# A change to a kernel

A Trainium2 kernel in raw Bass. Each change is traced through the code before it is run; then its result is given, and at the end why.

## The inputs

From the reference program:

~~~python
kernel_name = 'mk_vit_tower_cls_d2_tok_img1024_r4_af2195'
~~~

The reference program's inputs, by name, type and shape:

~~~text
x: float32 [32, 3, 96, 96]
cls_tok: float32 [1, 1, 256]
L0_tok_W: float32 [768, 256]
L0_tok_b: float32 [256]
L0_attn_Wq: float32 [256, 256]
L0_attn_bq: float32 [256]
L0_attn_Wk: float32 [256, 256]
L0_attn_bk: float32 [256]
L0_attn_Wv: float32 [256, 256]
L0_attn_bv: float32 [256]
L0_attn_dist_emb: float32 [511, 16]
L0_attn_Wo: float32 [256, 256]
L0_attn_bo: float32 [256]
L0_attn_ln_gamma: float32 [256]
L0_attn_ln_beta: float32 [256]
L0_ffn_ln1_g: float32 [256]
L0_ffn_ln1_b: float32 [256]
L0_ffn_ln2_g: float32 [256]
L0_ffn_ln2_b: float32 [256]
L0_ffn_Wq: float32 [256, 256]
L0_ffn_bq: float32 [256]
L0_ffn_Wk: float32 [256, 256]
L0_ffn_bk: float32 [256]
L0_ffn_Wv: float32 [256, 256]
L0_ffn_bv: float32 [256]
L0_ffn_Wo: float32 [256, 256]
L0_ffn_bo: float32 [256]
L0_ffn_Wr: float32 [256, 8]
L0_ffn_br: float32 [8]
L0_ffn_e_w1: float32 [8, 256, 1024]
L0_ffn_e_b1: float32 [8, 1024]
L0_ffn_e_w2: float32 [8, 1024, 256]
L0_ffn_e_b2: float32 [8, 256]
L1_attn_Wq: float32 [256, 256]
L1_attn_bq: float32 [256]
L1_attn_Wk: float32 [256, 256]
L1_attn_bk: float32 [256]
L1_attn_Wv: float32 [256, 256]
L1_attn_bv: float32 [256]
L1_attn_Wo: float32 [256, 256]
L1_attn_bo: float32 [256]
L1_attn_m: float32 [16]
L1_ffn_qw: float32 [256, 256]
L1_ffn_qb: float32 [256]
L1_ffn_kw: float32 [256, 64]
L1_ffn_kb: float32 [64]
L1_ffn_vw: float32 [256, 64]
L1_ffn_vb: float32 [64]
L1_ffn_ow: float32 [256, 256]
L1_ffn_ob: float32 [256]
L1_ffn_gate_w: float32 [256, 8]
L1_ffn_w1: float32 [8, 256, 512]
L1_ffn_w2: float32 [8, 512, 256]
L1_ffn_norm1_w: float32 [256]
L1_ffn_norm2_w: float32 [256]
~~~

## The kernel

This version passes the check below. Parts that the changes do not touch are left out, as marked.

~~~python
from contextlib import ExitStack
import numpy as np
import concourse.bass as bass
from concourse import mybir
F32 = mybir.dt.float32
I32, U32 = mybir.dt.int32, mybir.dt.uint32
ALU = mybir.AluOpType
ACT = mybir.ActivationFunctionType
AX = mybir.AxisListType
IMAGES, PER = 32, 3
GROUPS = -(-IMAGES // PER)
PATCH, SIDE = 16, 6
# ... lines 13 to 20 stand in the diff
CT = E // 128
HC = HEADS // CT
PK = 3 * PATCH * PATCH // 128
HALVES = 2
HQ = HC // HALVES
# ... lines 26 to 41 stand in the diff
STEPS = -(-IMAGES * SEQ // STEP)
BUFS = 2
# ... lines 44 to 53 left out
COLS = ["a_bq", "a_bk", "a_bv", "f_g1", "f_b1", "f_g2", "f_b2", "f_bq", "f_bk", "f_bv",
        "g_qb", "g_kb", "g_vb", "l_m"]
MATS = ["a_Wq", "a_Wk", "a_Wv", "a_Wo", "f_Wq", "f_Wk", "f_Wv", "f_Wo", "l_Wq", "l_Wk", "l_Wv",
        "l_Wo", "g_Wq", "g_Wk", "g_Wv", "g_Wo"]
def build_tower(nc, A):
    ctx = ExitStack()
    with ctx:
        def sb(name, shape, dtype=F32):
            return ctx.enter_context(nc.sbuf_tensor("sb_" + name, shape, dtype))
        def sem(name):
            return ctx.enter_context(nc.semaphore(name))
        banks8 = ctx.enter_context(nc.psum_tensor("banks", [128, 8, 512], F32))
# ... lines 66 to 73 stand in the diff
        of_image = of_image_all[0:TOK]
        same_head = sb("same_head", [128, 128])
        before_all = sb("before", [PAD, TOK])
        before = before_all[0:TOK, :]
# ... lines 78 to 89 left out
        cols = sb("cols", [128, len(COLS), CT])
        mats = sb("mats", [128, len(MATS), CT, E])
# ... lines 92 to 99 stand in the diff
        br0 = br0_all[0:TOK, :]
# ... lines 101 to 105 left out
        def col(name, c):
            return cols[:, COLS.index(name), c:c + 1]
        def mat(name, c, lo=0, hi=E):
            return mats[:, MATS.index(name), c, lo:hi]
# ... lines 110 to 118 left out
        top8, chosen, exped, gate, position, wide, left = (
            sb(n, [TOK, GROUPS, EXPERTS]) for n in ("top8", "chosen", "exped", "gate", "position", "wide", "left"))
        score, first = (sb(n, [TOK, GROUPS, EXPERTS]) for n in ("score", "first"))
# ... lines 122 to 146 left out
        XS_dram = [nc.dram_tensor(f"XS_dram{i}", [EXPERTS * SLOTS[i], E], F32, kind="Internal").ap() for i in range(2)]
        SPARE_dram = nc.dram_tensor("SPARE_dram", [TILE, E], F32, kind="Internal").ap()
        rel_scratch = {n: nc.dram_tensor("scratch_" + n, [PAD, REL * HEADS], F32, kind="Internal").ap()
                       for n in ("q", "k")}
# ... lines 151 to 179 stand in the diff
                    L["work2_pad"] = sb(f"{tag}_{n}", [PAD, E])
# ... lines 181 to 189 stand in the diff
            return L
# ... lines 191 to 199 stand in the diff
        count_psum = bank[1][0:TOK, 368:368 + EXPERTS]
        logits1_psum = bank[7][0:TOK, 480:480 + EXPERTS]
        s_zeroed = sem("s_zeroed")
# ... lines 203 to 209 left out
        qe = qe_all[0:TOK]
# ... lines 211 to 215 left out
        ln.update(xin=a1["xin"], hold=a1["hold"], xT=a1["xT"], q=a1["vB"][0:TOK], qT=a1["qT"], cT=a1["cT"],
                           sq=a1["sc"][:, 0:2 * E].rearrange("p (i e) -> p i e", i=2),
                           km=kb_flat[0:TOK, 0:PER * E].rearrange("p (j e) -> p j e", j=PER),
                           kv=kb_flat[:, PER * E:2 * PER * E].rearrange("p (c j d) -> p c j d", c=CT, j=PER))
        for n, shape in dict(ss=[TOK, 2, HEADS], ri=[TOK, 2, HEADS], st=[TOK, 6], mv=[TOK, 2],
                             va=[TOK, 1], rs=[TOK, 1]).items():
# ... lines 222 to 233 left out
        s_qe_psum = sem("s_qe_psum")
        s_qe = sem("s_qe")
# ... lines 236 to 277 left out
        s_both = [[sem(f"s_both{k}{i}") for i in range(len(of))] for k, of in enumerate((SPANS, ENDS))]
        fin = dict(ms=sb("fin_ms", [TOK, GROUPS]), rs=sb("fin_rs", [TOK, GROUPS]))
        A_MATS, F_MATS = 4, 8
        rows_in = A["rows"].rearrange("r e -> (r e)").partition_broadcast(128)
# ... lines 282 to 290 stand in the diff
                      (same_head[:], A["c_same_head"]), (before_all[:], A["c_before"]), (rev8_all[:], A["c_rev8"]),
                      (slot_base_all[:], A["c_slot_base"]), (real_all[:], A["c_real"]), (fulls[:], A["c_fulls"]),
# ... lines 293 to 302 left out
        def carry_pe(free):
            nc.tensor.matmul(free[0:1, 0:1], ident[:, 0:1], ident[:, 0:1], start=True, stop=True)
        def after(eng, done, count, most=GROUPS):
            if not isinstance(count, int):
                eng.wait_ge(done, count)
            elif count > 0:
                eng.wait_ge(done, min(count, most))
# ... lines 310 to 313 left out
        def is_first(t):
            return isinstance(t, int) and t == 0
# ... lines 316 to 357 left out
        def load_expert(eng, M, e, b, done):
            up, down = (A["e_w1"], A["e_w2"]) if M is m0 else (A["g_w1"], A["g_w2"])
            for dst, src in ((w_up[b][:, 0:CT * M["width"]], up), (w_dn[b][:, 0:M["nf"] * E], down)):
                eng.dma_start(dst, src[bass.ds(e, 1)].rearrange("o p n -> p (o n)")).then_inc(done, 16)
            if M is m0:
                eng.dma_start(b_up[b][:], A["eb1"][bass.ds(e, 1)].rearrange("o p n -> p (o n)")).then_inc(done, 16)
# ... lines 364 to 366 left out
        def _(sp):
            def load(pairs, done):
# ... lines 369 to 385 stand in the diff
                if f3:
# ... lines 387 to 390 left out
            def next_patches(n):
                sp.wait_ge(s_tok, n + 1)
                at = bass.ds(n + 1, 1)
                sp.dma_start(patches_flat, A["xT"][at].rearrange("o p k t -> p (o k t)")).then_inc(s_patch, 16)
# ... lines 395 to 481 left out
        def _(pe):
# ... lines 483 to 491 left out
                    last = nc.tensor.transpose(L["in_psum"][:, c * TOK:(c + 1) * TOK], L["xin"][:, c * 128:(c + 1) * 128],
                                               ident[0:TOK, 0:TOK])
# ... lines 494 to 503 left out
            def project_once(L, n, p):
                for c in range(CT):
# ... lines 506 to 516 stand in the diff
                for c in range(CT):
# ... lines 518 to 526 stand in the diff
                last.then_inc(L["s_s_psum"], 1)
# ... lines 528 to 559 stand in the diff
                for c in range(CT):
                    last = nc.tensor.matmul(L["o_psum"][0:TOK, 0:E], L["cT"][:, c, :], mat(f"{p}_Wo", c),
                                            start=(c == 0), stop=(c == CT - 1))
# ... lines 563 to 598 stand in the diff
                    last = nc.tensor.transpose(dst[:, c * TOK:(c + 1) * TOK], src[:, c * 128:(c + 1) * 128],
                                               ident[0:TOK, 0:TOK])
                last.then_inc(s_psum, 1)
# ... lines 602 to 607 left out
            def rank(M, last=False):
# ... lines 609 to 619 left out
                else:
                    flat = chosen[:].rearrange("p g e -> p (g e)")
                    nc.tensor.matmul(dst, before[:, :], flat[:, 0:EARLY * EXPERTS], start=True, stop=False,
                                     skip_group_check=True)
# ... lines 624 to 630 left out
                router(psum[0:TOK, 480:480 + EXPERTS], n, s_nT, nT, wr0, s_log)
# ... lines 632 to 640 stand in the diff
                    embed(n)
# ... lines 642 to 651 left out
                if f4:
# ... lines 653 to 678 stand in the diff
# ... lines 679 to 692 left out
# ... lines 693 to 699 stand in the diff
# ... lines 700 to 708 left out
            hold_clock(bank[3], 1)
# ... lines 710 to 716 stand in the diff
# ... lines 717 to 814 left out
                        last = nc.tensor.matmul(dst, ln["xT"][:, c, :], mat(f"l_W{w}", c),
                                                start=(c == 0), stop=(c == CT - 1))
# ... lines 817 to 836 left out
                        last = nc.tensor.matmul(ln["cT_psum"][:, at:at + SEQ], ln["kv"][:, c, j, :],
                                                ln["qT"][:, c, j * SEQ:(j + 1) * SEQ], start=True, stop=True)
# ... lines 839 to 842 left out
                    last = nc.tensor.matmul(ln["o_psum"][0:TOK, 0:E], ln["cT"][:, c, :], mat("l_Wo", c),
                                            start=(c == 0), stop=(c == CT - 1))
# ... lines 845 to 857 left out
            def second_layer(n, cos_next=True, cos=True, gqa=True, routed=True):
# ... lines 859 to 876 left out
                if cos_next:
# ... lines 878 to 885 stand in the diff
                    output(a3, m, "g")
# ... lines 887 to 902 left out
# ... lines 903 to 909 stand in the diff
# ... lines 910 to 915 left out
        def _(act):
            def copy_in(L, n):
# ... lines 918 to 928 stand in the diff
                for c in range(CT):
                    last = nc.scalar.activation(L["xT"][:, c, :], src[:, c * TOK:(c + 1) * TOK], ACT.Identity,
                                                bias=col(p + "_b1", c), scale=col(p + "_g1", c))
# ... lines 932 to 945 stand in the diff
            def queries_keys(L, n, bq, bk):
                act.wait_ge(L["s_qk_psum"], L["at"] + n + 1)
                for c in range(CT):
                    nc.scalar.activation(L["kT"][:, c, :], L["k_psum"][:, c * TOK:(c + 1) * TOK], ACT.Identity,
                                         bias=col(bk, c)).then_inc(L["s_kT"], 1)
# ... lines 951 to 961 left out
            def spread_queries(L, n):
                act.wait_ge(L["s_qT"], n + 1)
                nc.scalar.activation(own_rows(L), L["qT"][:].rearrange("p c (j k) -> p c j k", k=SEQ), ACT.Copy)\
# ... lines 965 to 1004 stand in the diff
                    last = nc.scalar.activation(nT[:, c, :], psum[:, c * TOK:(c + 1) * TOK], ACT.Identity,
                                                bias=col("f_b2", c), scale=col("f_g2", c))
                last.then_inc(s_nT, 1)
                rows_kept(a2, n, n)
            def rows_kept(L, n, at):
                act.wait_ge(L["s_in2"], L["at"] + n + 1)
                nc.scalar.activation(of_group(SRC, n), L["work2"][:], ACT.Copy).then_inc(s_copied, 1)
# ... lines 1012 to 1030 left out
            def first_layer(n, r0=True, r1=True, f3=True, f4=True, zeros=None):
                if zeros is not None:
# ... lines 1033 to 1041 stand in the diff
                if f3:
# ... lines 1043 to 1045 left out
                if r1:
# ... lines 1047 to 1069 stand in the diff
            first_layer(0, r1=False, f3=False, f4=False)
# ... lines 1071 to 1075 left out
            first_layer(GROUPS, r0=False)
# ... lines 1077 to 1083 stand in the diff
            normed_T(m - 1, router0_psum[1])
# ... lines 1085 to 1091 stand in the diff
            def walked():
# ... lines 1093 to 1141 left out
            def sigmoid_exps(last=False):
                lo, hi = (EARLY, GROUPS) if last else (0, EARLY)
                act.wait_ge(s_glg, 1 + hi)
                nc.scalar.activation(exped[:, lo:hi, :], lg[:, lo:hi, :], ACT.Exp, scale=-1.0).then_inc(m1["s_exp"], 1)
            def second_layer(n, cos_next=True, cos=True, gqa=True, routed=True):
# ... lines 1147 to 1150 left out
                    cos_4(n)
# ... lines 1152 to 1167 stand in the diff
                    cos_inverse(n + 1)
# ... lines 1169 to 1180 left out
# ... lines 1181 to 1187 stand in the diff
# ... lines 1188 to 1197 left out
        def _(dve):
# ... lines 1199 to 1226 left out
            def keys(L, n):
                for c in range(CT):
                    dve.wait_ge(L["s_kT"], CT * (L["at"] + n) + c + 1)
                    nc.vector.tensor_tensor(
                        L["kB"][:, c], L["kT"][:, c, :, None].to_broadcast([128, TOK, HQ]),
                        head_of_row[:, None, :].to_broadcast([128, TOK, HQ]), ALU.mult).then_inc(L["s_kB"], 1)
            def values(L, n):
                dve.wait_ge(L["s_v_psum"], L["at"] + n + 1)
# ... lines 1235 to 1242 stand in the diff
                dve.wait_ge(L["s_s_psum"], n + 1)
                s = banks8[0:TOK, L["first"]:L["first"] + HALVES, 0:SEQ * HC].rearrange("p g (k h) -> p g k h", h=HC)
                o = L["sc"][:].rearrange("p (g k h) -> p g k h", g=HALVES, h=HC)
                mx = L["mx"][:].rearrange("p (g h) -> p g h", h=HC)
                link0(nc.vector.tensor_tensor(o, s, extra, ALU.add))
                link0(nc.vector.tensor_reduce(mx, o.rearrange("p g k h -> p g h k"), AX.X, ALU.max))
                nc.vector.tensor_tensor(o, o, mx[:, :, None, :].to_broadcast([TOK, HALVES, SEQ, HC]), ALU.subtract)\
                    .then_inc(L["s_shifted"], 1)
            distance_scores = relb[:, 0, :].rearrange("p (k g h) -> p g k h", g=HALVES, h=HC)
# ... lines 1252 to 1262 stand in the diff
                dve.wait_ge(a1["s_o_psum"], n + 1)
# ... lines 1264 to 1282 left out
            def shift1(n):
# ... lines 1284 to 1286 left out
                mx = a3["mx"][:].rearrange("p (g h) -> p g h", h=HC)
                link1(nc.vector.tensor_reduce(mx, s.rearrange("p g k h -> p g h k"), AX.X, ALU.max))
                nc.vector.tensor_tensor(o, s, mx[:, :, None, :].to_broadcast([TOK, HALVES, SEQ, HC]), ALU.subtract)\
# ... lines 1290 to 1296 stand in the diff
                    .then_inc(a3["s_probs"], 1)
# ... lines 1298 to 1659 left out
                nc.vector.tensor_tensor(of_group(H, n), ln["o_psum"][0:TOK, 0:E], ln["hold"][:], ALU.add).then_inc(ln["s_done"], 1)
# ... lines 1661 to 1752 left out
        def _(pool):
# ... lines 1754 to 1835 left out
            def get_back(n, first=False):
# ... lines 1837 to 1839 left out
                nc.gpsimd.tensor_copy(slot_get[:], slot[:, bass.ds(n * EXPERTS, 2)]).then_inc(s_slot_get, 1)
# ... lines 1841 to 1845 left out
# ... lines 1846 to 1853 stand in the diff
# ... lines 1854 to 1885 left out
# ... lines 1886 to 1891 stand in the diff
# ... lines 1892 to 1985 left out
def _layout(i):
# ... lines 1987 to 1998 left out
# ... lines 1999 to 2012 stand in the diff
# ... lines 2013 to 2015 left out
    cols = {f"{p}_b{w}": i[f"{l}_b{w}"] for p, l in (("a", "L0_attn"), ("f", "L0_ffn")) for w in "qkv"}
# ... lines 2017 to 2032 stand in the diff
    a["eb2"] = i["L0_ffn_e_b2"]
    for n, w in (("e_w1", "L0_ffn_e_w1"), ("e_w2", "L0_ffn_e_w2"), ("g_w1", "L1_ffn_w1"), ("g_w2", "L1_ffn_w2")):
        w = i[w]
        a[n] = w.reshape(EXPERTS, w.shape[1] // 128, 128, -1).transpose(0, 2, 1, 3).reshape(EXPERTS, 128, -1)
# ... lines 2037 to 2043 stand in the diff
    a["c_before"] = (t[:, None] < t[:TOK]).astype(f)
# ... lines 2045 to 2057 left out
    A = {n: nc.dram_tensor("in_" + n, v.shape, mybir.dt.from_np(v.dtype), kind="ExternalInput").ap()
         for n, v in arrays.items()}
# ... lines 2060 to 2064 left out
~~~

## The check

Each version is built for the chip and then run in the instruction-level simulator with its race detector on. The run must end, and the outputs must be finite and agree with the reference within bounds. A version can fail by a data race, a semaphore race, a deadlock, NaN or inf, wrong values, a read of memory that it has not written, or a refusal by the build. The simulator fills memory that was never written with NaN and refuses most reads of bytes that still belong to an earlier tile. The race detector takes semaphore waits and drains, with what follows from them, as order. Queue order serves between TensorE's matmuls and transposes, except in the row-tile case below; on another engine it does not order a compute instruction's write after an earlier compute instruction's read, whatever the distance. It also counts as data races, when nothing orders them, two engines on one PSUM bank and 32-partition quadrant, reads included; two matmuls from different row tiles of one tiling mode into one bank and quadrant; and two Pool instructions in which different Q7 cores both read or both write the same 16 partitions, the cores being counted from each operand's start partition. A wait on an engine's compute instruction covers its earlier compute instructions. Most reads of SBUF or PSUM bytes last written under another tensor's name are refused, padding included.

## Change 1, to the kernel above

~~~diff
--- before.py
+++ after.py
@@ -13,8 +13,6 @@
 SEQ = SIDE * SIDE + 1
 TOK = PER * SEQ
 PAD = -(-TOK // 16) * 16
-COL = 64
-PAIR = COL + SEQ
 CUT = SEQ // 16 * 16
 WHOLE = TOK // 16 * 16
 E, HEADS, HD = 256, 16, 16
@@ -26,16 +24,21 @@
 ROWS64 = 128 // HALVES
 HS = SEQ * HEADS
 REL = 2 * SEQ - 1
-REL_CUTS = (0, 37, 73)
-HPC = 3
-CHUNKS = -(-HEADS // HPC)
+QUARTERS = 4
+ROWS32 = 128 // QUARTERS
+H32 = ROWS32 // HD
+HPC = 2
+PITCH = 48
+CK = HPC * PITCH
+CHUNKS = HEADS // HPC
+V_ROWS = 128
 EXPERTS = 8
 F0, F1 = 1024, 512
 CAPACITY = int(1.25 * IMAGES * SEQ * 2 / EXPERTS)
 LAST_REAL = (IMAGES - (GROUPS - 1) * PER) * SEQ
 TILE = 128
 PARTS = 3
-V_MOVES = 16 * (PER + 1)
+V_MOVES = 16 * (1 + HPC)
 CHUNK = PARTS * TILE
 WIDE = 2
 STEP = WIDE * TILE
@@ -66,8 +69,8 @@
         bank = [banks8[:, i, :] for i in range(8)]
         ident = sb("ident", [128, 128])
         head_of_row = sb("head_of_row", [128, HQ])
-        third_of_head_all = sb("third_of_head", [PAD, HEADS])
-        third_of_head = third_of_head_all[0:TOK]
+        half_of_head_all = sb("half_of_head", [PAD, HEADS])
+        half_of_head = half_of_head_all[0:CK]
         causal_all = sb("causal", [PAD, SEQ])
         causal = causal_all[0:TOK]
         of_image_all = sb("of_image", [PAD, PER])
@@ -92,8 +95,8 @@
         wtok = sb("wtok", [128, PK, E])
         base_all = sb("base", [PAD, E])
         base = base_all[0:TOK, :]
-        relq = sb("relq", [128, REL, HQ])
-        relk = sb("relk", [128, REL, HQ])
+        relq = sb("relq", [128, REL, H32])
+        relk = sb("relk", [128, REL, H32])
         wr0 = sb("wr0", [128, CT, EXPERTS])
         wr1 = sb("wr1", [128, CT, EXPERTS])
         br0_all = sb("br0", [128, EXPERTS])
@@ -151,29 +154,31 @@
         def of_group(t, g, width=E):
             return t[:, bass.ds(g * width, width)]
         TURN0_LINKS, TURN0_POOL = 17, 4
-        def in_banks(q, k, v, v2, s_first, pT, c, cT, o, x):
-            return dict(q_psum=q, k_psum=k, v_psum=v[0:TOK, 0:E if v2 is None else 2 * E],
-                        v2_psum=None if v2 is None else v2[0:TOK, 0:E], first=s_first, pT_psum=pT,
-                        c_psum=c, cT_psum=cT, o_psum=o, in_psum=x)
+        def in_banks(q, k, v, v2, s_first, pT, cT, o, x):
+            rows_ = TOK if v2 is None else CK
+            return dict(q_psum=q, k_psum=k, v_psum=v[0:rows_, 0:E if v2 is None else 2 * E],
+                        v2_psum=None if v2 is None else v2[0:rows_, 0:E], first=s_first, pT_psum=pT,
+                        cT_psum=cT[:, 0:CT * TOK], o_psum=o, in_psum=x)
         W2 = CT * TOK
         BANKS = dict(
-            rel=in_banks(bank[1][:, 0:W2], bank[1][:, W2:2 * W2], bank[3], None, 1, (bank[2], bank[4]),
-                         (bank[7][:, 0:E], bank[7][:, E:2 * E]), bank[5], bank[5], bank[3][:, 0:W2]),
-            causal=in_banks(bank[5][:, 0:W2], bank[5][:, W2:2 * W2], bank[0], None, 5, (bank[4], bank[7]),
-                            (bank[0][:, 0:E], bank[0][:, E:2 * E]), bank[0], bank[2], bank[6][:, 0:W2]),
-            gqa=in_banks(bank[5][:, 0:W2], bank[6][:, 0:W2], bank[4], bank[3], 5, (bank[7], bank[6]),
-                         (bank[1], bank[2]), bank[1], bank[2], bank[0][:, E:E + W2]))
+            rel=in_banks(bank[1][:, 0:W2], bank[1][:, W2:2 * W2], bank[3], None, 1, (bank[2], bank[4]), bank[7], bank[5],
+                         bank[3][:, 0:W2]),
+            causal=in_banks(bank[5][:, 0:W2], bank[5][:, W2:2 * W2], bank[0], None, 5, (bank[4], bank[7]), bank[0], bank[2],
+                            bank[6][:, 0:W2]),
+            gqa=in_banks(bank[5][:, 0:W2], bank[6][:, 0:W2], bank[4], bank[3], 5, (bank[7], bank[6]), bank[1], bank[2],
+                         bank[0][:, E:E + W2]))
         DISTANCE_BANKS = (4, 6, 0, 4)
+        DIST = CT * H32
         def attention(tag, same_buffers=None):
             L = dict(tag=tag, at=0, **BANKS[tag])
             if same_buffers:
                 return {**same_buffers, **BANKS[tag], "tag": tag, "at": GROUPS,
-                        "s_x3": sem("gqa_x3"), "s_vB": sem("gqa_vB")}
+                        "s_x2": sem("gqa_x2"), "s_vB": sem("gqa_vB")}
             for n, shape in dict(
                     xin=[TOK, E], h0=[TOK, E], res=[TOK, E], hold=[TOK, E], work=[TOK, E], work2=[TOK, E],
                     xT=[128, CT, TOK], qT=[128, CT, TOK], kT=[128, CT, TOK], qM=[128, CT, PER, TOK],
-                    kB=[128, CT, TOK, HQ], vB=[PAD, PER, E], sc=[TOK, HS], pr=[TOK, HS],
-                    mx=[TOK, HEADS], sm=[TOK, HEADS], pT=[128, CHUNKS, TOK], cx=[PAIR, 2, E],
+                    kB=[128, CT, TOK, HQ], vB=[PAD, PER, E], sc=[TOK, HS], pr=[TOK, HEADS * PITCH],
+                    mx=[TOK, HEADS], sm=[TOK, HEADS], pT=[CK, CHUNKS, TOK],
                     cT=[128, CT, TOK], st=[TOK, 6], mv=[TOK, 2], va=[TOK, 2], rs=[TOK, 2],
                     st2=[TOK, 6], mv2=[TOK, 2], va2=[TOK, 1], rs2=[TOK, 1]).items():
                 if n == "work2":
@@ -181,9 +186,8 @@
                     L[n] = L["work2_pad"][0:TOK, :]
                 else:
                     L[n] = sb(f"{tag}_{n}", shape)
-            L["x3"] = L["pT"][:].rearrange("p t q -> p (t q)").rearrange("p (c j r k) -> p c j (r k)", c=CT, j=PER, r=HPC)
-            for n in ("xin", "xT_psum", "xT", "qk_psum", "v_psum", "qT", "kT", "qM", "kB", "v3", "v_moved", "s_psum",
-                      "shifted", "exped", "probs", "pT_psum", "pT", "c_psum", "cx", "cT_psum", "cT", "o_psum",
+            for n in ("xin", "xT_psum", "xT", "qk_psum", "v_psum", "qT", "kT", "qM", "kB", "v2", "v_moved", "s_psum",
+                      "shifted", "exped", "probs", "pT_psum", "pT", "cT_psum", "cT", "o_psum",
                       "stat", "rstd", "stat2", "rstd2", "in2", "bias_in", "done", "dve", "pool"):
                 if (tag, n) not in (("rel", "in2"), ("causal", "qT"), ("causal", "dve")):
                     L["s_" + n] = sem(f"{tag}_{n}")
@@ -191,9 +195,11 @@
         a1 = attention("rel")
         a2 = attention("causal")
         a3 = attention("gqa", same_buffers=a2)
+        a3["x2_flat"] = a1["kB"][:].rearrange("p c t h -> p (c t h)")[:, 0:CT * PER * CK]
+        a3["x2"] = a3["x2_flat"].rearrange("p (c j r) -> p c j r", c=CT, j=PER)
         for L, t in ((a1, y_rows), (a2, x_T)):
-            L["v3"] = t[0:TOK].rearrange("p a b -> p (a b)")
-            L["v_dram"] = nc.dram_tensor("values_" + L["tag"], [PER, PAD, E], F32, kind="Internal").ap()
+            L["v2"] = t[0:PAD].rearrange("p a b -> p (a b)")[:, 0:HPC * E]
+            L["v_dram"] = nc.dram_tensor("values_" + L["tag"], [V_ROWS, HPC * E], F32, kind="Internal").ap()
         tokens_psum = bank[3][0:TOK, 0:E]
         router0_psum = [bank[i] for i in (0, 1)]
         rank_psum = [[bank[i][0:TOK, at:at + n * EXPERTS] for at, n in ((256, EARLY), (352, 1))] for i in (1, 0)]
@@ -282,9 +288,10 @@
         embed_loads = [(wtok[:], A["wtok"])]
         rel_loads = [(ident[:], A["c_ident"]), (base_all[:], A["base"]), (cols[:], A["cols"]),
                      (mats[:, 0:A_MATS], A["mats"][:, 0:A_MATS]), (relq[:], A["relq"]), (relk[:], A["relk"]),
-                     (head_of_row[:], A["c_head_of_row"]), (third_of_head_all[:], A["c_third"]),
+                     (head_of_row[:], A["c_head_of_row"]), (half_of_head_all[:], A["c_half"]),
                      (rows_all[:].rearrange("p r e -> p (r e)"), rows_in)]
-        rel_loads += [(L["v_dram"][:, TOK:PAD, :].rearrange("j p e -> j (p e)"), A["c_spare"][0:PER, :]) for L in (a1, a2)]
+        rel_loads += [(L["v_dram"][PAD:V_ROWS, :], A["c_spare"][0:HPC * (V_ROWS - PAD), :].rearrange("(p r) e -> p (r e)", r=HPC))
+                      for L in (a1, a2)]
         causal_loads = [(mats[:, A_MATS:F_MATS], A["mats"][:, A_MATS:F_MATS]), (causal_all[:], A["c_causal"]),
                         (wr0[:], A["wr0"]), (br0_all[:], A["br0"].partition_broadcast(128))]
         late_loads = [(mats[:, F_MATS:], A["mats"][:, F_MATS:]), (of_image_all[:], A["c_of_image"]),
@@ -369,17 +376,18 @@
                 for dst, src in pairs:
                     sp.dma_start(dst, src).then_inc(done, 16)
             def values_through(L, n):
-                kept, before_, written = n + 1, V_MOVES * n, V_MOVES * n + 16 * PER
+                kept, before_, written = n + 1, V_MOVES * n, V_MOVES * n + 16
                 after(sp, L["s_v_moved"], before_, V_MOVES * GROUPS)
                 sp.sem_inc(s_idle, 1)
-                sp.wait_ge(L["s_v3"], kept)
-                for j in range(PER):
-                    sp.dma_start(L["v_dram"][j, 0:TOK, :].rearrange("(r k) e -> k r e", r=HPC),
-                                 L["v3"][j * SEQ:(j + 1) * SEQ, :].rearrange("p (r e) -> p r e", r=HPC))\
-                        .then_inc(L["s_v_moved"], 16)
+                sp.wait_ge(L["s_v2"], kept)
+                sp.dma_start(L["v_dram"][0:PAD, :], L["v2"]).then_inc(L["s_v_moved"], 16)
                 sp.wait_ge(L["s_v_moved"], written)
-                after(sp, L["s_c_psum"], n)
-                sp.dma_start(L["vB"][:], L["v_dram"].rearrange("j p e -> p j e")).then_inc(L["s_v_moved"], 16)
+                after(sp, L["s_cT_psum"], n)
+                d = L["v_dram"]
+                for r in range(HPC):
+                    own = bass.AP(tensor=d.tensor, offset=d.offset + r * E,
+                                  ap=[[HPC * E, PITCH], [SEQ * HPC * E, PER], [1, E]])
+                    sp.dma_start(L["vB"][r * PITCH:(r + 1) * PITCH, :, :], own).then_inc(L["s_v_moved"], 16)
             def first_layer(n, last=False, r0=True, f3=True):
                 if r0 and not last:
                     next_patches(n)
@@ -506,11 +514,11 @@
                     last = nc.tensor.matmul(L["v_psum"], L["xT"][:, c, :], mat(f"{p}_Wv", c), start=(c == 0), stop=(c == CT - 1))
                 last.then_inc(L["s_v_psum"], 1)
             def project_values(L, n, p):
-                pe.wait_ge(L["s_x3"], n + 1)
+                pe.wait_ge(L["s_x2"], n + 1)
                 for j in range(PER):
                     dst = (L["v_psum"][:, j * E:(j + 1) * E] if j < 2 else L["v2_psum"])
                     for c in range(CT):
-                        last = nc.tensor.matmul(dst, L["x3"][:, c, j, :], mat(f"{p}_Wv", c), start=(c == 0), stop=(c == CT - 1))
+                        last = nc.tensor.matmul(dst, L["x2"][:, c, j, :], mat(f"{p}_Wv", c), start=(c == 0), stop=(c == CT - 1))
                 last.then_inc(L["s_v_psum"], 1)
             def scores(L, n):
                 pe.wait_ge(L["s_qM"], L["at"] + n + 1)
@@ -518,9 +526,9 @@
                     pe.wait_ge(L["s_kB"], CT * (L["at"] + n) + c + 1)
                     for j in range(PER):
                         for g in range(HALVES):
-                            dst = banks8[0:TOK, L["first"] + g, 0:SEQ * HC].rearrange("p (k h) -> p k h", h=HC)
+                            dst = banks8[0:TOK, L["first"] + g, 0:SEQ * HC].rearrange("p (k t c h) -> p c k t h", t=2, c=CT, h=H32)
                             rows_ = slice(g * ROWS64, (g + 1) * ROWS64)
-                            last = nc.tensor.matmul(dst[:, :, c * HQ:(c + 1) * HQ], L["qM"][rows_, c, j, :],
+                            last = nc.tensor.matmul(dst[:, c], L["qM"][rows_, c, j, :],
                                                     L["kB"][rows_, c, j * SEQ:(j + 1) * SEQ, :],
                                                     start=(j == 0 and c == 0), stop=(j == PER - 1 and c == CT - 1),
                                                     skip_group_check=True)
@@ -528,32 +536,21 @@
             def transpose_probs(L, n):
                 pe.wait_ge(L["s_probs"], L["at"] + n + 1)
                 for t in range(CHUNKS):
-                    w = min(HPC * SEQ, HS - t * HPC * SEQ)
-                    dst = L["pT_psum"][t // 3][0:w, (t % 3) * TOK:(t % 3 + 1) * TOK]
-                    last = nc.tensor.transpose(dst, L["pr"][:, t * HPC * SEQ:t * HPC * SEQ + w], ident[0:TOK, 0:TOK])
+                    dst = L["pT_psum"][t // 4][0:CK, (t % 4) * TOK:(t % 4 + 1) * TOK]
+                    last = nc.tensor.transpose(dst, L["pr"][:, t * CK:(t + 1) * CK], ident[0:TOK, 0:TOK])
                 last.then_inc(L["s_pT_psum"], 1)
             def contexts(L, n):
                 pe.wait_ge(L["s_pT"], L["at"] + n + 1)
-                for pair in ((0, 1), (2,)):
-                    for t in range(CHUNKS):
-                        h = min(HPC, HEADS - t * HPC)
-                        at = t * HPC * HD
-                        for j in pair:
-                            top = j % 2 * COL
-                            last = nc.tensor.matmul(L["c_psum"][j // 2][top:top + SEQ, at:at + h * HD],
-                                                    L["pT"][0:h * SEQ, t, j * SEQ:(j + 1) * SEQ],
-                                                    L["vB"][0:h * SEQ, j, at:at + h * HD],
+                wide_ = HPC * HD
+                for c in range(CT):
+                    for j in range(PER):
+                        for i in range(CHUNKS // CT):
+                            t = c * (CHUNKS // CT) + i
+                            at = c * TOK + j * SEQ
+                            last = nc.tensor.matmul(L["cT_psum"][i * wide_:(i + 1) * wide_, at:at + SEQ],
+                                                    L["vB"][0:CK, j, t * wide_:(t + 1) * wide_],
+                                                    L["pT"][:, t, j * SEQ:(j + 1) * SEQ],
                                                     start=True, stop=True, skip_group_check=True)
-                last.then_inc(L["s_c_psum"], 1)
-            def transpose_ctx(L, n):
-                pe.wait_ge(L["s_cx"], L["at"] + n + 1)
-                carry_pe(L["cT_psum"])
-                for c in range(CT):
-                    at = c * PER * COL
-                    nc.tensor.transpose(L["cT_psum"][:, at:at + PAIR], L["cx"][:, 0, c * 128:(c + 1) * 128],
-                                        ident[0:PAIR, 0:PAIR])
-                    last = nc.tensor.transpose(L["cT_psum"][:, at + 2 * COL:at + 2 * COL + SEQ],
-                                               L["cx"][0:SEQ, 1, c * 128:(c + 1) * 128], ident[0:SEQ, 0:SEQ])
                 last.then_inc(L["s_cT_psum"], 1)
             def output(L, n, p):
                 pe.wait_ge(L["s_cT"], L["at"] + n + 1)
@@ -563,36 +560,32 @@
                 last.then_inc(L["s_o_psum"], 1)
             def embed(n):
                 pe.wait_ge(s_patch, 16 * (n + 1))
-                after(pe, a1["s_v3"], n)
+                after(pe, a1["s_v2"], n)
                 for k in range(PK):
                     last = nc.tensor.matmul(tokens_psum, patches[:, k, :], wtok[:, k, :],
                                             start=(k == 0), stop=(k == PK - 1))
                 last.then_inc(s_tok, 1)
-            def distances(n):
-                for i, (x, table) in enumerate(((a1["kT"], relk), (a1["qT"], relq))):
-                    for part in range(2):
-                        u = 2 * i + part
-                        lo, hi = REL_CUTS[part], REL_CUTS[part + 1]
-                        if u == 0:
-                            pe.wait_ge(a1["s_kT"], CT * (n + 1))
-                            after(pe, a1["s_pT"], n)
-                            after(pe, a2["s_shifted"], n - 2)
-                        if u == 1:
-                            after(pe, a2["s_xT"], n - 2)
-                        if u == 2:
-                            after(pe, a2["s_v3"], n - 2)
-                            pe.wait_ge(a1["s_qT"], n + 1)
-                        if u == 3:
-                            pe.wait_ge(s_qe, 4 * n + 1)
-                        for c in range(CT):
-                            for g in range(HALVES):
-                                dst = banks8[0:TOK, DISTANCE_BANKS[u] + g, 0:(hi - lo) * HC]
-                                rows_ = slice(g * ROWS64, (g + 1) * ROWS64)
-                                last = nc.tensor.matmul(
-                                    dst.rearrange("p (r h) -> p r h", h=HC)[:, :, c * HQ:(c + 1) * HQ],
-                                    x[rows_, c, :], table[rows_, lo:hi, :], start=(c == 0), stop=(c == CT - 1),
-                                    skip_group_check=True)
-                        last.then_inc(s_qe_psum, 1)
+            def distances(n, i):
+                x, table = ((a1["kT"], relk), (a1["qT"], relq))[i]
+                if i == 0:
+                    pe.wait_ge(a1["s_kT"], CT * (n + 1))
+                    after(pe, a1["s_pT"], n)
+                    after(pe, a2["s_shifted"], n - 2)
+                    after(pe, a2["s_xT"], n - 2)
+                else:
+                    after(pe, a2["s_v2"], n - 2)
+                    pe.wait_ge(a1["s_qT"], n + 1)
+                    pe.wait_ge(s_qe, 4 * n + 1)
+                for c in range(CT):
+                    for g in range(QUARTERS):
+                        at = DISTANCE_BANKS[2 * i + g // 2] + g % 2
+                        rows_ = slice(g * ROWS32, (g + 1) * ROWS32)
+                        last = nc.tensor.matmul(
+                            banks8[0:TOK, at, 0:REL * DIST].rearrange("p (r h) -> p r h", h=DIST)
+                            [:, :, c * H32:(c + 1) * H32],
+                            x[rows_, c, :], table[rows_, :, :], start=(c == 0), stop=(c == CT - 1),
+                            skip_group_check=True)
+                last.then_inc(s_qe_psum, 1)
             def router_T(L, dst, n, s_in, src, s_psum):
                 pe.wait_ge(s_in, L["at"] + n + 1)
                 for c in range(CT):
@@ -632,9 +625,6 @@
             def first_layer(n, r0=True, r1=True, f3=True, f4=True):
                 if f3:
                     transpose_in(a2, n - 3)
-                if f4:
-                    transpose_ctx(a2, n - 4)
-                if f3:
                     after(pe, a1["s_stat2"], n - 1)
                     project(a2, n - 3, "f")
                 if r0:
@@ -653,26 +643,26 @@
                     after(pe, a1["s_pT"], n)
                     output(a2, n - 4, "f")
                 if r0:
-                    distances(n)
+                    distances(n, 0)
                 if r1:
                     after(pe, s_qe, 4 * n + 2, 4 * GROUPS)
                     after(pe, a1["s_v_moved"], V_MOVES * n, V_MOVES * GROUPS)
                     contexts(a1, n - 1)
+                if r0:
+                    distances(n, 1)
+                    project_once(a1, n, "a")
                 if f4:
                     after(pe, s_qe, 4 * n + 3, 4 * GROUPS)
-                    after(pe, a2["s_v3"], n - 2)
+                    after(pe, a2["s_v2"], n - 2)
                     rows_T0(n - 4, router0_psum[0])
-                if r0:
-                    project_once(a1, n, "a")
                 if r1:
+                    output(a1, n - 1, "a")
+                if f3:
                     after(pe, s_qe, 4 * n + 4, 4 * GROUPS)
-                    transpose_ctx(a1, n - 1)
-                if f3:
+                    after(pe, a1["s_cT"], n)
                     transpose_probs(a2, n - 3)
                 if f4:
                     logits0(n - 4, router0_psum[0])
-                if r1:
-                    output(a1, n - 1, "a")
                 if f3:
                     after(pe, s_lg, n - 3)
                     after(pe, a2["s_v_moved"], V_MOVES * (n - 2), V_MOVES * GROUPS)
@@ -693,7 +683,6 @@
             first_layer(GROUPS, r0=False)
             first_layer(GROUPS + 1, r0=False, r1=False)
             m = GROUPS - 1
-            transpose_ctx(a2, m - 1)
             transpose_in(a2, m)
             output(a2, m - 1, "f")
             pe.wait_ge(a1["s_stat2"], GROUPS)
@@ -710,7 +699,6 @@
             pe.wait_ge(a2["s_v_moved"], V_MOVES * GROUPS)
             contexts(a2, m)
             hold_clock(bank[3], 1)
-            transpose_ctx(a2, m)
             output(a2, m, "f")
             hold_clock(bank[3], 4)
             rows_T0(m, router0_psum[1])
@@ -878,8 +866,6 @@
                     cos_block_2(n + 1)
                 if cos:
                     transpose_in(a3, n)
-                if gqa:
-                    transpose_ctx(a3, m)
                 if cos:
                     project(a3, n, "g")
                 if gqa:
@@ -903,7 +889,6 @@
             rank(m1)
             transpose_probs(a3, n)
             contexts1(n)
-            transpose_ctx(a3, n)
             output(a3, n, "g")
             hold_clock(bank[4], 20)
             rows_T1(n)
@@ -918,11 +903,13 @@
                 act.wait_ge(L["s_xT_psum"], L["at"] + n + 1)
                 nc.scalar.activation(L["xT"][:].rearrange("p c t -> p (c t)"), L["in_psum"], ACT.Copy)\
                     .then_inc(L["s_xT"], 1)
-            def copy_three(L, n):
+            def copy_twice(L, n):
+                if is_first(n):
+                    act.wait_ge(s_zeroed, 2)
                 nc.scalar.activation(
-                    L["x3"].rearrange("p c j (r k) -> p (c j) r k", r=HPC),
+                    L["x2"].rearrange("p c j (r k) -> p (c j) r k", r=HPC)[:, :, :, 0:SEQ],
                     L["in_psum"].rearrange("p (cj k) -> p cj k", k=SEQ)[:, :, None, :]
-                    .to_broadcast([128, CT * PER, HPC, SEQ]), ACT.Copy).then_inc(L["s_x3"], 1)
+                    .to_broadcast([128, CT * PER, HPC, SEQ]), ACT.Copy).then_inc(L["s_x2"], 1)
             def copy_scaled(L, n, p):
                 act.wait_ge(L["s_xT_psum"], L["at"] + n + 1)
                 src = L["in_psum"]
@@ -932,14 +919,11 @@
                 last.then_inc(L["s_xT"], 1)
             def values_kept(L, n):
                 act.wait_ge(L["s_v_psum"], n + 1)
-                after(act, L["s_v_moved"], V_MOVES * n - 16, V_MOVES * GROUPS)
-                whole = HEADS // HPC * HPC * HD
-                own = bass.AP(tensor=L["v3"].tensor, offset=L["v3"].offset,
-                              ap=[L["v3"].ap[0], [E + HD, HPC], [HPC * HD, HEADS // HPC], [1, HD]])
-                nc.scalar.activation(
-                    own,
-                    L["v_psum"][:, 0:whole].rearrange("p (t r d) -> p r t d", r=HPC, d=HD), ACT.Copy)
-                nc.scalar.activation(L["v3"][:, whole:E], L["v_psum"][:, whole:E], ACT.Copy).then_inc(L["s_v3"], 1)
+                after(act, L["s_v_moved"], V_MOVES * (n - 1) + 16, V_MOVES * GROUPS)
+                own = bass.AP(tensor=L["v2"].tensor, offset=L["v2"].offset,
+                              ap=[[L["v2"].ap[0][0], TOK], [E + HD, HPC], [HPC * HD, CHUNKS], [1, HD]])
+                nc.scalar.activation(own, L["v_psum"].rearrange("p (t r d) -> p r t d", r=HPC, d=HD), ACT.Copy)\
+                    .then_inc(L["s_v2"], 1)
             def own_rows(L):
                 blocks = L["qM"][:].rearrange("p c j (i k) -> p c (j i) k", k=SEQ)
                 return blocks[:, :, 0:PER * PER:PER + 1, :]
@@ -965,40 +949,33 @@
                     .then_inc(L["s_qM"], 1)
             def exps(L, n):
                 act.wait_ge(L["s_shifted"], L["at"] + n + 1)
-                nc.scalar.activation(L["pr"][:].rearrange("p (g h k) -> p g k h", g=HALVES, h=HC),
+                nc.scalar.activation(L["pr"][:].rearrange("p (g h k) -> p g k h", g=HALVES, h=HC)[:, :, 0:SEQ],
                                      L["sc"][:].rearrange("p (g k h) -> p g k h", g=HALVES, h=HC), ACT.Exp,
                                      scale=HD ** -0.5)\
                     .then_inc(L["s_exped"], 1)
             def probs_T(L, n):
                 act.wait_ge(L["s_pT_psum"], L["at"] + n + 1)
-                full = HPC * SEQ
-                nc.scalar.activation(L["pT"][0:full, 0:3, :].rearrange("p t q -> p (t q)"), L["pT_psum"][0][0:full, 0:3 * TOK], ACT.Copy)
-                nc.scalar.activation(L["pT"][0:full, 3:5, :].rearrange("p t q -> p (t q)"), L["pT_psum"][1][0:full, 0:2 * TOK], ACT.Copy)
-                nc.scalar.activation(L["pT"][0:SEQ, 5, :], L["pT_psum"][1][0:SEQ, 2 * TOK:3 * TOK], ACT.Copy)\
-                    .then_inc(L["s_pT"], 1)
-            def ctx_out(L, n):
-                act.wait_ge(L["s_c_psum"], L["at"] + n + 1)
-                nc.scalar.activation(L["cx"][:, 0, :], L["c_psum"][0][0:PAIR, 0:E], ACT.Copy)
-                nc.scalar.activation(L["cx"][0:SEQ, 1, :], L["c_psum"][1][0:SEQ, 0:E], ACT.Copy).then_inc(L["s_cx"], 1)
+                for i in range(2):
+                    last = nc.scalar.activation(L["pT"][:, 4 * i:4 * i + 4, :].rearrange("p t q -> p (t q)"),
+                                                L["pT_psum"][i][0:CK, 0:4 * TOK], ACT.Copy)
+                last.then_inc(L["s_pT"], 1)
             def ctx_T(L, n, bv):
                 act.wait_ge(L["s_cT_psum"], L["at"] + n + 1)
                 for c in range(CT):
-                    src = L["cT_psum"][:, c * PER * COL:(c + 1) * PER * COL].rearrange("p (j k) -> p j k", k=COL)
-                    last = nc.scalar.activation(L["cT"][:, c, :].rearrange("p (j k) -> p j k", k=SEQ), src[:, :, 0:SEQ],
-                                                ACT.Identity, bias=col(bv, c))
+                    last = nc.scalar.activation(L["cT"][:, c, :], L["cT_psum"][:, c * TOK:(c + 1) * TOK], ACT.Identity,
+                                                bias=col(bv, c))
                 last.then_inc(L["s_cT"], 1)
             def distances(n, parts):
                 for u in parts:
-                    i, part = 1 - u // 2, u % 2
-                    lo, hi = REL_CUTS[part], REL_CUTS[part + 1]
+                    i, pair = 1 - u // 2, u % 2
                     at = DISTANCE_BANKS[u]
-                    act.wait_ge(s_qe_psum, 4 * n + u + 1)
-                    if part == 0:
+                    act.wait_ge(s_qe_psum, 2 * n + u // 2 + 1)
+                    if pair == 0:
                         after(act, s_qe_out[i], 16 * n, 16 * GROUPS)
                     nc.scalar.activation(
-                        qe[:, i, lo * HEADS:hi * HEADS].rearrange("p (r g h) -> p g r h", g=HALVES, h=HC),
-                        banks8[0:TOK, at:at + HALVES, 0:(hi - lo) * HC]
-                        .rearrange("p g (r h) -> p g r h", h=HC), ACT.Copy).then_inc(s_qe, 1)
+                        qe[:, i, :].rearrange("p (r t g h) -> p t g r h", t=HALVES, g=2, h=DIST)[:, pair],
+                        banks8[0:TOK, at:at + 2, 0:REL * DIST].rearrange("p g (r h) -> p g r h", h=DIST), ACT.Copy)\
+                        .then_inc(s_qe, 1)
             def normed_T(n, psum):
                 act.wait_ge(s_nT_psum, n + 1)
                 for c in range(CT):
@@ -1033,9 +1010,6 @@
                     empty_slots(zeros)
                 if f3:
                     copy_scaled(a2, n - 3, "f")
-                if f4:
-                    ctx_T(a2, n - 4, "f_bv")
-                if f3:
                     queries_keys(a2, n - 3, "f_bq", "f_bk")
                 if r1:
                     exps(a1, n - 1)
@@ -1047,23 +1021,21 @@
                     probs_T(a1, n - 1)
                 if r0:
                     queries_keys(a1, n, "a_bq", "a_bk")
-                    distances(n, (0, 1, 2))
+                    distances(n, (0, 1))
+                if r1:
+                    ctx_T(a1, n - 1, "a_bv")
+                if r0:
+                    distances(n, (2, 3))
                 if f3:
                     exps(a2, n - 3)
                 if r0:
                     spread_queries(a1, n)
-                    distances(n, (3,))
-                if r1:
-                    ctx_out(a1, n - 1)
+                    values_kept(a1, n)
                 if f4:
                     normed_T(n - 4, router0_psum[0])
-                if r0:
-                    values_kept(a1, n)
-                if r1:
-                    ctx_T(a1, n - 1, "a_bv")
                 if f3:
                     probs_T(a2, n - 3)
-                    ctx_out(a2, n - 3)
+                    ctx_T(a2, n - 3, "f_bv")
             act.wait_ge(s_const, 16 * N_CONST)
             act.wait_ge(s_zeroed, 1)
             act.wait_ge(s_padded, 1)
@@ -1077,7 +1049,6 @@
             first_layer(GROUPS + 1, r0=False, r1=False)
             empty_chunks()
             m = GROUPS - 1
-            ctx_T(a2, m - 1, "f_bv")
             copy_scaled(a2, m, "f")
             queries_keys(a2, m, "f_bq", "f_bk")
             values_kept(a2, m)
@@ -1085,7 +1056,6 @@
             gate_exps()
             exps(a2, m)
             probs_T(a2, m)
-            ctx_out(a2, m)
             ctx_T(a2, m, "f_bv")
             normed_T(m, router0_psum[1])
             gate_exps(last=True)
@@ -1152,16 +1122,14 @@
                 if cos_next:
                     cos_1(n + 1)
                 if gqa:
-                    ctx_out(a3, m)
+                    ctx_T(a3, m, "g_vb")
                 if routed:
                     src_T(n - 2)
                 if cos:
                     copy_in(a3, n)
-                    copy_three(a3, n)
+                    copy_twice(a3, n)
                 if cos_next:
                     cos_2(n + 1)
-                if gqa:
-                    ctx_T(a3, m, "g_vb")
                 if cos:
                     queries_keys(a3, n, "g_qb", "g_kb")
                 if cos_next:
@@ -1181,7 +1149,6 @@
             src_T(m - 1)
             sigmoid_exps()
             probs_T(a3, m)
-            ctx_out(a3, m)
             ctx_T(a3, m, "g_vb")
             src_T(m)
             sigmoid_exps(last=True)
@@ -1235,8 +1202,8 @@
                 for lo, hi, src in ((0, 2, L["v_psum"]), (2, 3, L["v2_psum"])):
                     w = (hi - lo)
                     v = src.rearrange("p (j h d) -> p j h d", j=w, h=HEADS)
-                    m_ = third_of_head[:, None, :, None].to_broadcast([TOK, w, HEADS, HD])
-                    last = nc.vector.tensor_tensor(L["vB"][0:TOK, lo:hi, :].rearrange("p j (h d) -> p j h d", h=HEADS),
+                    m_ = half_of_head[:, None, :, None].to_broadcast([CK, w, HEADS, HD])
+                    last = nc.vector.tensor_tensor(L["vB"][0:CK, lo:hi, :].rearrange("p j (h d) -> p j h d", h=HEADS),
                                                    v, m_, ALU.mult)
                 last.then_inc(L["s_vB"], 1)
             def shift(L, n, extra):
@@ -1252,11 +1219,11 @@
             causal_mask = causal[:, None, :, None].to_broadcast([TOK, HALVES, SEQ, HC])
             def sums(L, n):
                 dve.wait_ge(L["s_exped"], n + 1)
-                p = L["pr"][:].rearrange("p (h k) -> p h k", h=HEADS)
+                p = L["pr"][:].rearrange("p (h k) -> p h k", h=HEADS)[:, :, 0:SEQ]
                 link0(nc.vector.tensor_reduce(L["sm"][:], p, AX.X, ALU.add))
                 link0(nc.vector.reciprocal(L["sm"][:], L["sm"][:]))
             def scaled(L, n):
-                p = L["pr"][:].rearrange("p (h k) -> p h k", h=HEADS)
+                p = L["pr"][:].rearrange("p (h k) -> p h k", h=HEADS)[:, :, 0:SEQ]
                 nc.vector.tensor_tensor(p, p, L["sm"][:, :, None].to_broadcast([TOK, HEADS, SEQ]), ALU.mult)\
                     .then_inc(L["s_probs"], 1)
             def rel_post(n):
@@ -1290,7 +1257,7 @@
                     .then_inc(a3["s_shifted"], 1)
             def normalise1(n):
                 dve.wait_ge(a3["s_exped"], a3["at"] + n + 1)
-                p = a3["pr"][:].rearrange("p (h k) -> p h k", h=HEADS)
+                p = a3["pr"][:].rearrange("p (h k) -> p h k", h=HEADS)[:, :, 0:SEQ]
                 link1(nc.vector.tensor_reduce(a3["sm"][:], p, AX.X, ALU.add))
                 link1(nc.vector.reciprocal(a3["sm"][:], a3["sm"][:]))
                 nc.vector.tensor_tensor(p, p, a3["sm"][:, :, None].to_broadcast([TOK, HEADS, SEQ]), ALU.mult)\
@@ -1846,8 +1813,9 @@
             for i, value in enumerate((EPS, EPS_A, EPS_R)):
                 nc.gpsimd.memset(eps[:, i:i + 1], value)
             nc.gpsimd.memset(ones[:], 1.0)
-            nc.gpsimd.memset(a1["v3"][:], 0.0)
-            nc.gpsimd.memset(a2["v3"][:], 0.0)
+            for L in (a1, a2):
+                nc.gpsimd.memset(L["v2"], 0.0)
+                nc.gpsimd.memset(L["pr"][:], 0.0)
             nc.gpsimd.memset(a2["qM"][:], 0.0)
             nc.gpsimd.memset(a1["qM"][:], 0.0).then_inc(s_zeroed, 1)
             pool.wait_ge(s_zeroed, 1)
@@ -1886,6 +1854,7 @@
             pool.wait_ge(m0["s_slots"], 1)
             wait_alone()
             place_rows(m0, range(0, 5))
+            nc.gpsimd.memset(a3["x2_flat"], 0.0).then_inc(s_zeroed, 1)
             causal_rstd2(m)
             place_rows(m0, range(5, EARLY))
             pool.wait_ge(s_copied, GROUPS)
@@ -1999,14 +1968,14 @@
     per_kv = HEADS // (i["L1_ffn_kw"].shape[1] // HD)
     def spread(w):
         return np.repeat(w.reshape(w.shape[:-1] + (-1, HD)), per_kv, axis=-2).reshape(w.shape[:-1] + (E,))
-    def by_half(w):
-        heads = w.reshape(w.shape[:-1] + (HALVES, CT, HQ, HD))
+    def by_quarter(w):
+        heads = w.reshape(w.shape[:-1] + (QUARTERS, CT, H32, HD))
         return np.swapaxes(heads, -4, -3).reshape(w.shape)
     mats = {f"{p}_W{w}": i[f"{l}_W{w}"] for p, l in (("a", "L0_attn"), ("f", "L0_ffn"), ("l", "L1_attn"))
             for w in "qkvo"}
     mats |= {"g_Wq": i["L1_ffn_qw"], "g_Wk": spread(i["L1_ffn_kw"]), "g_Wv": spread(i["L1_ffn_vw"]),
              "g_Wo": i["L1_ffn_ow"]}
-    mats |= {f"{p}_W{w}": by_half(mats[f"{p}_W{w}"]) for p in "afg" for w in "qk"}
+    mats |= {f"{p}_W{w}": by_quarter(mats[f"{p}_W{w}"]) for p in "afg" for w in "qk"}
     a["mats"] = np.stack([_by_tile(mats[n]) for n in MATS], 1)
     rows = {"a_bo": i["L0_attn_bo"], "a_g": i["L0_attn_ln_gamma"], "a_b": i["L0_attn_ln_beta"],
             "f_bo": i["L0_ffn_bo"], "l_bq": i["L1_attn_bq"], "l_bk": i["L1_attn_bk"], "l_bv": i["L1_attn_bv"],
@@ -2017,16 +1986,16 @@
     cols |= {"f_g1": i["L0_ffn_ln1_g"], "f_b1": i["L0_ffn_ln1_b"], "f_g2": i["L0_ffn_ln2_g"],
              "f_b2": i["L0_ffn_ln2_b"], "g_qb": i["L1_ffn_qb"], "g_kb": spread(i["L1_ffn_kb"]),
              "g_vb": spread(i["L1_ffn_vb"]), "l_m": np.repeat(i["L1_attn_m"], HD)}
-    cols |= {n: by_half(cols[n]) for n in ("a_bq", "a_bk", "f_bq", "f_bk", "g_qb", "g_kb")}
+    cols |= {n: by_quarter(cols[n]) for n in ("a_bq", "a_bk", "f_bq", "f_bk", "g_qb", "g_kb")}
     a["cols"] = np.stack([cols[n].reshape(CT, 128).T for n in COLS], 1)
     emb = i["L0_attn_dist_emb"]
     last = emb.shape[0] // 2
     near = emb[last - (SEQ - 1):last + SEQ]
     for n, t in (("relq", near[::-1]), ("relk", near)):
-        wide = np.zeros((HC, HD, REL, HQ), f)
+        wide = np.zeros((HC, HD, REL, H32), f)
         for h in range(HC):
-            wide[h, :, :, h % HQ] = t.T
-        a[n] = wide.reshape(128, REL, HQ)
+            wide[h, :, :, h % H32] = t.T
+        a[n] = wide.reshape(128, REL, H32)
     a["wr0"], a["wr1"] = _by_tile(i["L0_ffn_Wr"]), _by_tile(i["L1_ffn_gate_w"])
     a["br0"] = i["L0_ffn_br"]
     a["eb1"] = i["L0_ffn_e_b1"].reshape(EXPERTS, F0 // 128, 128).transpose(0, 2, 1)
@@ -2037,7 +2006,7 @@
     p, t = np.arange(128), np.arange(PAD)
     a["c_ident"] = np.eye(128, dtype=f)
     a["c_head_of_row"] = (p[:, None] // HD % HQ == np.arange(HQ)).astype(f)
-    a["c_third"] = (t[:, None] // SEQ == np.arange(HEADS) % HPC).astype(f)
+    a["c_half"] = (t[:, None] // PITCH == np.arange(HEADS) % HPC).astype(f)
     a["c_causal"] = np.where(np.arange(SEQ) > t[:, None] % SEQ, f(MASKED), f(0))
     a["c_of_image"] = (t[:, None] // SEQ == np.arange(PER)).astype(f)
     a["c_same_head"] = (p[:, None] // HD == p // HD).astype(f)
~~~

### Trace

1. The diff in order.
- Constants: COL, PAIR and REL_CUTS go. HPC=2, PITCH=48, CK=96, CHUNKS=8, H32=2 and V_MOVES=48 arrive.
- `half_of_head` is rows 0:96 of a [112,16] tensor. `relq`/`relk` become [128,73,2].
- `in_banks`: `c_psum` goes. rel has cT in bank 7 and o in bank 5, causal has cT in bank 0, gqa has cT in bank 1.
- Buffers: `pr` becomes [111,768], `pT` [96,8,111], `cx` and `x3` go, `x2` lies in a1's `kB`, `v2` is 512 wide, `v_dram` is [128,512].
- SP `values_through`: one store and two loads.
- PE: scores permuted, 8 probability transposes, contexts written straight into `cT_psum`, distances in quarters, `first_layer` reordered.
- ACT: `copy_twice`, `values_kept`, `exps`, `probs_T`, `ctx_T`, distances and their order. `ctx_out` goes.
- DVE: masks and sums on 37 of 48. Pool: new memsets. Host: `by_quarter`, tables, `c_half`.

2. Is the head order consistent? `by_quarter` puts head 4q+2c+h at tile c, row 32q+16h. `head_of_row` gives local index 2(q%2)+h, and the destination `(k t c h)` puts it at 4t+2c+h inside half g, with q=2g+t. That is head 8g+4t+2c+h. The distance store `(r t g h)` gives 8t+4g+2c+h with quarter 2t+g, the same head. `wide[h,:,:,h % H32]` matches rows in a 32-row strip. The score output is [111,37,2,2] against a moving operand [64,37,4]. Both hold 148 elements; the printed code does not show whether the builder wants equal shapes.

3. Values path. `own` in `values_kept` reaches 272r+32t+d, at most 511, inside 512; odd heads land in the second block. The store covers rows 0:112, with row 111 zero from the Pool memset. The loads read row k+37j, at most 47+74=121, below 128; rows 112 to 127 come from 32 rows of `c_spare`, whose contents are not printed. Padding probabilities are zero through `memset(L["pr"][:], 0.0)`, so finite padding adds nothing. ACT passes `s_zeroed` before it writes `pr`.

4. Semaphore counts of that path. For n=0: store to 16, loads to 48. For n=1: 64, then 96. ACT for n=1 waits 48*0+16=16, the finished store of group 0. SP waits 48n before the next store, and `s_cT_psum` n before overwriting `vB`; contexts(n-1) now increments exactly that. PE waits 48n before contexts(n-1). All agree.

5. Contexts: [96,32] stationary, [96,37] moving, [32,37] out at partitions 0, 32, 64, 96. t=4c+i gives channels 128c+32i, correct. K=96 starts at partition 0, so there is one row tile. Bank 7 was written by the quarter-3 distances of i=0; `after(pe, s_qe, 4*n + 2, ...)` closes that.

6. x2: 576 of 888 floats of a1's `kB`. The Pool memset follows `m0["s_slots"]`, whose producers are not printed, and `copy_twice` waits `s_zeroed` 2 on its first trip. Projection output is [96,256], masked by t//48 against head parity. Shapes agree; the printed lines do not show any other later user of a1's `kB`.

7. Distance banks. `DISTANCE_BANKS = (4, 6, 0, 4)`. For i=0 the quarters go to banks 4,5,6,7. For i=1 they go to 0,1,4,5: g=3 uses DISTANCE_BANKS[3]+1 = 5. Each bank gets one row tile within a call, and i=1 waits `s_qe` 4n+1, so the part 0 copy of banks 4 and 5 is over.

8. Who frees banks 4 and 5 after i=1? ACT's u=3 copy reads `banks8[0:TOK, 4:6, 0:292]` and makes `s_qe` 4n+4. The removed code had `after(pe, s_qe, 4 * n + 4, ...)` in front of `transpose_ctx(a1, n - 1)`, and hence in front of `output(a1, n - 1)`. The new code places that wait under `if f3:`, after `output(a1, n - 1, "a")`. rel's `o_psum` is bank[5], so output writes bank 5, partitions 0:111, columns 0:256. Does another wait cover it?

9. Trip n=1 (r0 and r1 true, f3 and f4 false). PE: distances(1,0); wait s_qe 6; contexts(a1,0) raises s_cT_psum to 1; distances(1,1) waits s_qe 5 and s_qT 2, fills banks 0,1,4,5 and raises s_qe_psum to 4; project_once(a1,1) has no wait; output(a1,0) waits only `s_cT` 1. ACT: distances(1,(0,1)) brings s_qe to 6; ctx_T(a1,0) brings s_cT to 1; only then distances(1,(2,3)) reads banks 0,1 and then 4,5. So s_cT=1 is signalled before the u=3 read, and nothing makes PE wait for s_qe 8. PE writes bank 5 with start=True while ACT has yet to read, or is reading, the quarter-3 query distances there.

10. A middle trip, n=5: f4 adds `after(pe, s_qe, 4*n + 3)`, that is 23, which covers u=2 only; u=3 makes 24. rows_T0's own wait is not printed in full, but trip n=1 does not run it. At n=11 r0 is false, so no distances are pending. The fault therefore occurs at n=1, and again at n=2 and n=3.

11. Could ACT's place in order still serve? A wait on s_cT covers ACT instructions up to ctx_T, and the u=3 copy is after it. The Trainium skill's page "PSUM — Partial Sum Buffer" says that TensorE writing and ScalarE reading one bank and quadrant at once is a collision that the hardware does not arbitrate. Here even the same bytes overlap.

12. The remaining consumers: `transpose_probs(a2)` into banks 4 and 7 waits for s_qe 4n+4 and `s_cT` of a1, so banks 4 and 7 close. `rows_T0` in bank 0 is closed by 4n+3. The last trips have no distances.

13. Weighing: the unordered pair at bank 5, PE output(a1, 0) against ACT's u=3 copy at n=1, is present on every schedule, since no semaphore path joins them. The score operand shapes are only a faint chance of a refusal. The forecast is a data race on PSUM bank 5, with overwritten distances as a possible consequence.

Verdict before the run: it fails with a data race (chance of passing: 5 in 100).

### Result

The version failed with a data race.

~~~text
PsumBankConflict: PSUM bank conflict (core 0): Activation READ(banks) and the earlier PE WRITE(banks) both use PSUM bank 5, partitions 0-31, and nothing orders them: the earlier instruction is PE instruction #118 and engine Activation is only synchronized with PE instructions through #114.
Prior Instruction I-767 :  PE Matmult out=[dt.float32@banks_set+2560:[[4096, 111], [1, 256]]] in=[dt.float32@sb_mats_set+1792:[[8192, 128], [1, 256]], dt.float32@sb_rel_cT_set+111:[[222, 128], [1, 111]]] start_tensor_calc=False stop_tensor_calc=True tile_size=(128, 128) tile_position=(0, 0)  update:S[rel_o_psum]++1
Current Instruction I-3466 : ACT Activation wait:S[s_qe_psum]>=4 out=[dt.float32@sb_mid_set+8:[[3520, 111], [4, 2], [16, 73], [1, 4]]] in=[dt.float32@banks_set+2048:[[4096, 111], [512, 2], [1, 292]], 0, 1, 0] func=ActivationFunctionType.Copy  update:S[s_qe]++1
~~~

## Trying a fix

Steps 8 and 9 found it: the PE write of 256 columns from `sb_rel_cT`, updating `rel_o_psum`, is `output(a1, n - 1, "a")`, and the Activation read waiting `s_qe_psum` 4 is u=3 at n=1. The output needs its own wait for `s_qe` 4n+4.

~~~diff
--- before.py
+++ after.py
@@ -657,4 +657,5 @@
                     rows_T0(n - 4, router0_psum[0])
                 if r1:
+                    after(pe, s_qe, 4 * n + 4, 4 * GROUPS)
                     output(a1, n - 1, "a")
                 if f3:
~~~

The wait puts the u=3 copy before the write to bank 5. It cannot close a cycle: that copy needs both `distances` calls and `ctx_T`, whose PE work is issued earlier. In the last trips the cap 4 * GROUPS keeps the count reachable. The later wait under `if f3:` stays and becomes mostly redundant. What remains is a second fault hidden behind the first, likely in the left-out second layer or the `x2` buffer in `kB`. Chance of passing: 72 in 100.

The patched version passed the check.

The run confirms that the added wait removes the report and that nothing hidden behind it fails the check; the suspected second fault did not show. The patched version was not run on a chip. The patch cures the fault. It gives up only the overlap of `output(a1, n - 1, "a")` with the copies of u=2 and u=3, and in the printed `first_layer` the same wait under `if f3:` now adds nothing.

## Why change 1 failed

The deciding rule is the check's, on two engines in one PSUM bank and quadrant, backed by the skill's PSUM page. Before the change, the wait for `s_qe` 4n+4 stood ahead of `transpose_ctx(a1, n - 1)` and so, by PE's queue order, ahead of the output.

On a chip, the output could overwrite columns 0:256 of the quarter-3 distances before they are copied, besides the collision itself (not run).

The trace in hindsight. The forecast was right, and by the real cause. Steps 8 and 9 decided it, and they hold: the message shows the bank, the trip and the copy, and the missing wait for `s_qe` 8 is read from the code. Step 10 names only n=1, 2 and 3, yet its own count, 23 against 24, leaves n=4 to 10 open as well on the printed lines, unless a wait inside the partly hidden `rows_T0` closes them. Steps 3 (`c_spare` contents) and 6 (`m0["s_slots"]`, later users of `kB`) rested on left-out lines. The patched version keeps those lines and the score operands of step 2, so in the simulator these doubts are settled: no refusal, no fault there. It says nothing about the chip.

To carry over. When a removed stage or a reordering moves a wait that frees a PSUM bank, list every writer of that bank after the reads it guarded. Check that a wait at or ahead of that writer on its engine, directly or through other engines, is passed only once the last reader is done. Look both at trips where an `if` skips the moved wait and at trips where the wait runs but only after the writer.
